# Split float32r projection, paired row statistics, and normalisation shared between ScalarE and VectorE in the ring-pipelined GNN layer

A Trainium2 kernel in raw Bass, reviewed for correctness before it was run.

## The reference

~~~python
import numpy as np
import jax
import jax.numpy as jnp
def _softmax(x, axis=-1):
    return jax.nn.softmax(x, axis=axis)
def _gelu(x):
    return jax.nn.gelu(x, approximate=True)
def _silu(x):
    return jax.nn.silu(x)
def _sigmoid(x):
    return jax.nn.sigmoid(x)
def _layernorm(x, axis=-1, eps=1e-05):
    m = jnp.mean(x, axis=axis, keepdims=True)
    v = jnp.var(x, axis=axis, keepdims=True)
    return (x - m) / jnp.sqrt(v + eps)
def _scatter_add(tgt, idx, src, axis=0):
    return tgt.at[idx].add(src)
def _segment_sum(src, seg, n):
    return jax.ops.segment_sum(src, seg, n)
kernel_name = 'mk_adj_resnorm_d1_adj_r2_a54746'
def setup_inputs(seed: int=0):
    np.random.seed(seed)
    _w = jnp.asarray
    def _rec_inputs():
        import jax
        import jax.numpy as jnp
        _gk = jax.random.key(seed)
        x = -0.001547 + 1.001 * jax.random.normal(jax.random.fold_in(_gk, 1), (64, 128, 128), jnp.float32)
        _w = (1.0 + jnp.arange(128, dtype=jnp.float32)) ** (-0.5)
        _w = _w / _w.mean()
        _pij = jnp.clip(0.015625 * _w[:, None] * _w[None, :], 0.0, 1.0)
        _a = jax.random.uniform(jax.random.fold_in(_gk, 2), (64, 128, 128)) < _pij
        _a = jnp.logical_or(_a, jnp.eye(128, dtype=bool))
        adj = _a.astype(jnp.int32)
        _nm = jnp.ones((64, 128), dtype=bool)
        nodemask = jnp.where(_nm, 1.0, 0.0).astype(jnp.float32)
        return (x, adj, nodemask)
    x, adj, nodemask = _rec_inputs()
    def _L0_gnn_setup():
        import jax, jax.numpy as jnp
        import numpy as np
        D_MODEL = 128
        NUM_REL = 40
        def _direction(x, W, Wg, b, bg, adj, rel_ids):
            h = x @ W.T
            g = h @ Wg.T
            vals = (h[:, :, None, :] + b) * jax.nn.sigmoid(g[:, :, None, :] + bg)
            onehot = (adj[..., None] == rel_ids).astype(h.dtype)
            return jnp.einsum('bnmr,bmrd->bnd', onehot, vals)
        key = jax.random.key(seed)
        ks = jax.random.split(key, 16)
        B, N, d = (2, 256, D_MODEL)
        s = 0.02
        inp = {'node': jax.random.normal(ks[0], (B, N, d), dtype=jnp.float32), 'node_mask': jnp.ones((B, N), dtype=jnp.float32), 'adj_mat': jax.random.randint(ks[1], (B, N, N), 0, 41, dtype=jnp.int32), 'W_fwd': jax.random.normal(ks[2], (d, d), dtype=jnp.float32) * s, 'W_bwd': jax.random.normal(ks[3], (d, d), dtype=jnp.float32) * s, 'W_loop': jax.random.normal(ks[4], (d, d), dtype=jnp.float32) * s, 'Wg_fwd': jax.random.normal(ks[5], (d, d), dtype=jnp.float32) * s, 'Wg_bwd': jax.random.normal(ks[6], (d, d), dtype=jnp.float32) * s, 'Wg_loop': jax.random.normal(ks[7], (d, d), dtype=jnp.float32) * s, 'b_fwd': jax.random.normal(ks[8], (NUM_REL - 1, d), dtype=jnp.float32) * s, 'b_bwd': jax.random.normal(ks[9], (NUM_REL - 1, d), dtype=jnp.float32) * s, 'b_loop': jax.random.normal(ks[10], (1, d), dtype=jnp.float32) * s, 'bg_fwd': jax.random.normal(ks[11], (NUM_REL - 1, d), dtype=jnp.float32) * s, 'bg_bwd': jax.random.normal(ks[12], (NUM_REL - 1, d), dtype=jnp.float32) * s, 'bg_loop': jax.random.normal(ks[13], (1, d), dtype=jnp.float32) * s}
        return inp
    _L0_gnn_all = _L0_gnn_setup()
    _L0_gnn_in = {k: v for k, v in _L0_gnn_all.items() if k in ('W_fwd', 'W_bwd', 'W_loop', 'Wg_fwd', 'Wg_bwd', 'Wg_loop', 'b_fwd', 'b_bwd', 'b_loop', 'bg_fwd', 'bg_bwd', 'bg_loop')}
    del _L0_gnn_all
    return {'x': x, 'adj': adj, 'nodemask': nodemask, 'L0_gnn_W_fwd': _L0_gnn_in['W_fwd'], 'L0_gnn_W_bwd': _L0_gnn_in['W_bwd'], 'L0_gnn_W_loop': _L0_gnn_in['W_loop'], 'L0_gnn_Wg_fwd': _L0_gnn_in['Wg_fwd'], 'L0_gnn_Wg_bwd': _L0_gnn_in['Wg_bwd'], 'L0_gnn_Wg_loop': _L0_gnn_in['Wg_loop'], 'L0_gnn_b_fwd': _L0_gnn_in['b_fwd'], 'L0_gnn_b_bwd': _L0_gnn_in['b_bwd'], 'L0_gnn_b_loop': _L0_gnn_in['b_loop'], 'L0_gnn_bg_fwd': _L0_gnn_in['bg_fwd'], 'L0_gnn_bg_bwd': _L0_gnn_in['bg_bwd'], 'L0_gnn_bg_loop': _L0_gnn_in['bg_loop']}
def reference(x, adj, nodemask, L0_gnn_W_fwd, L0_gnn_W_bwd, L0_gnn_W_loop, L0_gnn_Wg_fwd, L0_gnn_Wg_bwd, L0_gnn_Wg_loop, L0_gnn_b_fwd, L0_gnn_b_bwd, L0_gnn_b_loop, L0_gnn_bg_fwd, L0_gnn_bg_bwd, L0_gnn_bg_loop):
    import jax
    import jax.numpy as jnp
    def _L0_gnn_ref(node, node_mask, adj_mat, W_fwd, W_bwd, W_loop, Wg_fwd, Wg_bwd, Wg_loop, b_fwd, b_bwd, b_loop, bg_fwd, bg_bwd, bg_loop):
        import jax, jax.numpy as jnp
        import numpy as np
        D_MODEL = 128
        NUM_REL = 40
        def _direction(x, W, Wg, b, bg, adj, rel_ids):
            h = x @ W.T
            g = h @ Wg.T
            vals = (h[:, :, None, :] + b) * jax.nn.sigmoid(g[:, :, None, :] + bg)
            onehot = (adj[..., None] == rel_ids).astype(h.dtype)
            return jnp.einsum('bnmr,bmrd->bnd', onehot, vals)
        rels = jnp.arange(2, NUM_REL + 1, dtype=adj_mat.dtype)
        rel1 = jnp.array([1], dtype=adj_mat.dtype)
        adj_t = jnp.swapaxes(adj_mat, -1, -2)
        out = _direction(node, W_fwd, Wg_fwd, b_fwd, bg_fwd, adj_mat, rels)
        out = out + _direction(node, W_bwd, Wg_bwd, b_bwd, bg_bwd, adj_t, rels)
        out = out + _direction(node, W_loop, Wg_loop, b_loop, bg_loop, adj_t, rel1)
        return jax.nn.relu(out)
    x = _layernorm(x + _L0_gnn_ref(x, nodemask, adj, L0_gnn_W_fwd, L0_gnn_W_bwd, L0_gnn_W_loop, L0_gnn_Wg_fwd, L0_gnn_Wg_bwd, L0_gnn_Wg_loop, L0_gnn_b_fwd, L0_gnn_b_bwd, L0_gnn_b_loop, L0_gnn_bg_fwd, L0_gnn_bg_bwd, L0_gnn_bg_loop), axis=-1)
    return x
_drawn_inputs = setup_inputs
def setup_inputs(seed=0):
    import zlib
    import numpy as np
    out = dict(_drawn_inputs(seed))
    spreads = {}
    factors = {'L0_gnn_Wg_loop': 8.0, 'L0_gnn_bg_loop': 41.459}
    for name, (base, spread) in spreads.items():
        noise = np.random.default_rng([zlib.crc32(name.encode()), seed]).standard_normal(out[name].shape)
        drawn = base * np.exp(spread * noise) if base else spread * noise
        out[name] = jnp.asarray(drawn.astype(out[name].dtype))
    for name, factor in factors.items():
        out[name] = (out[name] * factor).astype(out[name].dtype)
    return out
~~~

## The kernel before

This version passed the check below.

~~~python
from contextlib import ExitStack
import numpy as np
import concourse.bass as bass
from concourse import mybir
F32 = mybir.dt.float32
BF16 = mybir.dt.bfloat16
I32 = mybir.dt.int32
U32 = mybir.dt.uint32
ALU = mybir.AluOpType
ACT = mybir.ActivationFunctionType
AX = mybir.AxisListType
B = 64
N = 128
D = 128
R = 39
FIRST_REL = 2
EPS = 1e-5
GB = 4
GROUPS = B // GB
RING = 4
ROUNDS = GROUPS // RING
STORE_LAG = 7
def gnn_resnorm_kernel(nc, x, adj, w_fwd, w_bwd, w_loop, wg_fwd, wg_bwd, wg_loop,
                       b_fwd, b_bwd, b_loop, bg_fwd, bg_bwd, bg_loop, out):
    x_g = x.rearrange("(g b) n d -> g n b d", b=GB)
    adj_g = adj.rearrange("(g b) n m -> g n b m", b=GB)
    out_g = out.rearrange("(g b) n d -> g n b d", b=GB)
    ctx = ExitStack()
    with ctx:
        def sb(name, shape, dt):
            return ctx.enter_context(nc.sbuf_tensor(name, shape, dt))
        def sem(name):
            return ctx.enter_context(nc.semaphore(name))
        def ring_sem(name):
            return [sem(f"{name}{k}") for k in range(RING)]
        ident = sb("ident", [128, 128], F32)
        ones = sb("ones", [128, 128], BF16)
        minus_half = sb("minus_half", [128, GB], F32)
        w_nat = sb("w_nat", [128, 3, D], F32)
        wg_nat = sb("wg_nat", [128, 3, D], F32)
        wgT = sb("wgT", [128, 3, D], F32)
        wcat_loop = sb("wcat_loop", [128, 2, D], F32)
        bias_f = sb("bias_f", [128, 2, D], F32)
        bias_r = sb("bias_r", [128, 2, D], F32)
        bias_p = sb("bias_p", [128, 3, 2, D], BF16)
        bias_s = sb("bias_s", [128, 2, D], F32)
        bias_rows = sb("bias_rows", [128, 2, 2, D], BF16)
        x_sb = sb("x_sb", [128, RING, GB, D], F32)
        adj_sb = sb("adj_sb", [128, RING, GB, N], I32)
        mask = sb("mask", [128, RING, GB, N], F32)
        xT = sb("xT", [128, RING, GB * N], F32)
        gate = sb("gate", [128, 2, GB, D], F32)
        vals = sb("vals", [128, RING, GB, D], F32)
        y = sb("y", [128, RING, GB, D], F32)
        o_sb = sb("o_sb", [128, RING, GB, D], F32)
        bn = sb("bn", [128, RING, GB, 6], F32)
        mean_var = sb("mean_var", [128, RING, GB, 2], F32)
        var_eps = sb("var_eps", [128, RING, GB], F32)
        neg_mean = sb("neg_mean", [128, RING, GB], F32)
        rstd = sb("rstd", [128, RING, GB], F32)
        shift = sb("shift", [128, RING, GB], F32)
        excess = sb("excess", [128, RING, GB, N], BF16)
        row_excess = sb("row_excess", [128, GROUPS], F32)
        row_max = sb("row_max", [128, 1], F32)
        all_max = sb("all_max", [1, 1], F32)
        general = sb("general", [1, 1], I32)
        wcat_dir = sb("wcat_dir", [128, 4, D], F32)
        rel_b = sb("rel_b", [128, R, 2, D], F32)
        rel_bg = sb("rel_bg", [128, R, 2, D], F32)
        rel_id = sb("rel_id", [128, R], F32)
        gx = sb("gx", [128, D], F32)
        gadj = sb("gadj", [128, N], I32)
        gadj_pair = sb("gadj_pair", [128, 2, N], F32)
        gxT = sb("gxT", [128, N], F32)
        gh = sb("gh", [128, 4, D], F32)
        gh_b = sb("gh_b", [128, 2, D], F32)
        gg_b = sb("gg_b", [128, 2, D], F32)
        ggate = sb("ggate", [128, 2, D], F32)
        gvals = sb("gvals", [128, 2, D], F32)
        gmask = sb("gmask", [128, 2, N], F32)
        gy = sb("gy", [128, D], F32)
        gbn = sb("gbn", [128, 6], F32)
        gmv = sb("gmv", [128, 2], F32)
        gve = sb("gve", [128, 1], F32)
        grstd = sb("grstd", [128, 1], F32)
        go = sb("go", [128, D], F32)
        xT_ps = [ctx.enter_context(nc.psum_tensor(f"xT_ps{i}", [128, 512], F32)) for i in range(2)]
        hg_ps = [ctx.enter_context(nc.psum_tensor(f"hg_ps{i}", [128, GB, 2, D], F32)) for i in range(2)]
        sum_ps = [ctx.enter_context(nc.psum_tensor(f"sum_ps{i}", [128, GB, D], F32)) for i in range(2)]
        weights_in = sem("weights_in")
        bias_in = sem("bias_in")
        ident_cleared = sem("ident_cleared")
        ident_ready = sem("ident_ready")
        const_ready = sem("const_ready")
        wT_done = sem("wT_done")
        wT_copied = sem("wT_copied")
        wprod_done = sem("wprod_done")
        wcat_ready = sem("wcat_ready")
        bias_step = sem("bias_step")
        x_in = ring_sem("x_in")
        adj_in = ring_sem("adj_in")
        mask_ready = ring_sem("mask_ready")
        adj_tested = ring_sem("adj_tested")
        xT_done = ring_sem("xT_done")
        xT_ready = ring_sem("xT_ready")
        hg_done = ring_sem("hg_done")
        gate_ready = ring_sem("gate_ready")
        vals_ready = ring_sem("vals_ready")
        sums_done = ring_sem("sums_done")
        y_ready = ring_sem("y_ready")
        bn_done = ring_sem("bn_done")
        stats_ready = ring_sem("stats_ready")
        rstd_step = sem("rstd_step")
        shift_ready = ring_sem("shift_ready")
        o_ready = ring_sem("o_ready")
        stored = ring_sem("stored")
        waits_apart = sem("waits_apart")
        row_max_ready = sem("row_max_ready")
        row_max_T = sem("row_max_T")
        all_max_ready = sem("all_max_ready")
        general_ready = sem("general_ready")
        g_weights_in = sem("g_weights_in")
        g_rel_in = sem("g_rel_in")
        g_rel_id = sem("g_rel_id")
        g_wT_done = sem("g_wT_done")
        g_wT_copied = sem("g_wT_copied")
        g_wprod_done = sem("g_wprod_done")
        g_wcat_ready = sem("g_wcat_ready")
        g_in = sem("g_in")
        g_adj_f = sem("g_adj_f")
        g_T_done = sem("g_T_done")
        g_T_ready = sem("g_T_ready")
        g_h_done = sem("g_h_done")
        g_h_copied = sem("g_h_copied")
        g_loop_gate = sem("g_loop_gate")
        g_loop_vals = sem("g_loop_vals")
        g_loop_sum = sem("g_loop_sum")
        g_biased = sem("g_biased")
        g_h_biased = sem("g_h_biased")
        g_gate = sem("g_gate")
        g_vals = sem("g_vals")
        g_rel_sum = sem("g_rel_sum")
        g_stat = sem("g_stat")
        g_rstd = sem("g_rstd")
        g_o = sem("g_o")
        g_stored = sem("g_stored")
        def run_slots(eng, slot, lag, peeled=1):
            for s in range(peeled * RING):
                slot(s // RING, s % RING)
            with eng.Fori(peeled, ROUNDS) as rnd:
                for k in range(RING):
                    slot(rnd, k)
            for s in range(lag):
                slot(ROUNDS + s // RING, s % RING)
        def at(rnd, k, back):
            q = (k - back) // RING
            if isinstance(rnd, int) and not 0 <= rnd + q < ROUNDS:
                return None
            return (k - back) % RING, (rnd + q if q else rnd)
        def wait(eng, sems, group, unit=1):
            if group is not None:
                k, rnd = group
                eng.wait_ge(sems[k], (rnd + 1) * unit)
        def wait_apart(eng, one, value):
            eng.wait_ge(one, value)
            eng.sem_inc(waits_apart, 1)
        def wait_all_stored(eng):
            for k in range(RING):
                eng.wait_ge(stored[k], 16 * ROUNDS)
        block = ctx.enter_context(nc.Block())
        @block.sync
        def _(sp):
            sp.dma_start(w_nat[:, 0, :], w_loop).then_inc(weights_in, 16)
            sp.dma_start(wg_nat[:, 0, :], wg_loop).then_inc(weights_in, 16)
            sp.dma_start(bias_f[:, 0, :], b_loop.partition_broadcast(128)).then_inc(bias_in, 16)
            sp.dma_start(bias_f[:, 1, :], bg_loop.partition_broadcast(128)).then_inc(bias_in, 16)
            def slot(rnd, k):
                here = at(rnd, k, 0)
                if here is not None:
                    if at(rnd, k, RING) is not None:
                        wait_apart(sp, y_ready[k], rnd)
                    group = rnd * RING + k
                    sp.dma_start(x_sb[:, k, :, :], x_g[group]).then_inc(x_in[k], 16)
                    wait(sp, adj_tested, at(rnd, k, RING))
                    wait(sp, mask_ready, at(rnd, k, RING))
                    sp.dma_start(adj_sb[:, k, :, :], adj_g[group]).then_inc(adj_in[k], 16)
                back = at(rnd, k, STORE_LAG)
                if back is not None:
                    j = back[0]
                    wait_apart(sp, o_ready[j], back[1] + 1)
                    sp.dma_start(out_g[back[1] * RING + j], o_sb[:, j, :, :]).then_inc(stored[j], 16)
            run_slots(sp, slot, STORE_LAG, peeled=2)
            wait_all_stored(sp)
            sp.wait_ge(general_ready, 1)
            with sp.If(sp.value_load(general[0:1, 0:1]) != 0):
                for i, w in ((1, w_fwd), (2, w_bwd)):
                    sp.dma_start(w_nat[:, i, :], w).then_inc(g_weights_in, 16)
                for i, w in ((1, wg_fwd), (2, wg_bwd)):
                    sp.dma_start(wg_nat[:, i, :], w).then_inc(g_weights_in, 16)
                for i, (b, bg) in enumerate(((b_fwd, bg_fwd), (b_bwd, bg_bwd))):
                    sp.dma_start(rel_b[:, :, i, :], b.partition_broadcast(128)).then_inc(g_rel_in, 16)
                    sp.dma_start(rel_bg[:, :, i, :], bg.partition_broadcast(128)).then_inc(g_rel_in, 16)
                with sp.Fori(0, B) as b:
                    sp.dma_start(gx[:, :], x[b]).then_inc(g_in, 16)
                    sp.dma_start(gadj[:, :], adj[b]).then_inc(g_in, 16)
                    sp.wait_ge(g_o, b + 1)
                    sp.dma_start(out[b], go[:, :]).then_inc(g_stored, 16)
                    wait_apart(sp, g_stored, 16 * (b + 1))
        @block.gpsimd
        def _(pool):
            pool.memset(ident[:, :], 0.0).then_inc(ident_cleared, 1)
            pool.memset(ones[:, :], 1.0).then_inc(const_ready, 1)
            pool.memset(minus_half[:, :], -0.5).then_inc(const_ready, 1)
            pool.wait_ge(ident_cleared, 1)
            pool.affine_select(out=ident[:, :], in_=ident[:, :], compare_op=ALU.not_equal, fill=1.0,
                               base=0, pattern=[[-1, 128]], channel_multiplier=1).then_inc(ident_ready, 1)
            pool.wait_ge(const_ready, 2)
            def rstd_of(rnd, k):
                wait_apart(pool, stats_ready[k], rnd + 1)
                pool.tensor_scalar(var_eps[:, k, :], mean_var[:, k, :, 1], EPS, 1.0, ALU.add, ALU.mult)
                pool.tensor_scalar(neg_mean[:, k, :], mean_var[:, k, :, 0], -1.0, 0.0, ALU.mult, ALU.add)\
                    .then_inc(rstd_step, 1)
                step = 2 * (rnd * RING + k)
                pool.wait_ge(rstd_step, step + 1)
                pool.tensor_tensor(rstd[:, k, :], var_eps[:, k, :], minus_half[:, :], ALU.pow)\
                    .then_inc(rstd_step, 1)
                pool.wait_ge(rstd_step, step + 2)
                pool.tensor_tensor(shift[:, k, :], neg_mean[:, k, :], rstd[:, k, :], ALU.mult)\
                    .then_inc(shift_ready[k], 1)
            def slot(rnd, k):
                here = at(rnd, k, 0)
                if here is not None:
                    wait(pool, sums_done, at(rnd, k, RING))
                    wait_apart(pool, adj_in[k], 16 * (rnd + 1))
                    pool.tensor_scalar(mask[:, k, :, :], adj_sb[:, k, :, :], 1.0, 0.0, ALU.mult, ALU.add)\
                        .then_inc(mask_ready[k], 1)
                back = at(rnd, k, 3)
                if back is not None:
                    rstd_of(back[1], back[0])
            run_slots(pool, slot, 3)
            wait_all_stored(pool)
            pool.wait_ge(general_ready, 1)
            with pool.If(pool.value_load(general[0:1, 0:1]) != 0):
                pool.iota(rel_id[:, :], pattern=[[1, R]], base=FIRST_REL, channel_multiplier=0,
                          allow_small_or_imprecise_dtypes=True).then_inc(g_rel_id, 1)
                with pool.Fori(0, B) as b:
                    wait_apart(pool, g_in, 32 * (b + 1))
                    pool.tensor_copy(gadj_pair[:, 1, :], gadj[:, :]).then_inc(g_adj_f, 1)
                    wait_apart(pool, g_stat, 3 * b + 3)
                    pool.tensor_scalar(gve[:, :], gmv[:, 1:2], EPS, 1.0, ALU.add, ALU.mult).then_inc(g_rstd, 1)
                    pool.wait_ge(g_rstd, 2 * b + 1)
                    pool.tensor_tensor(grstd[:, :], gve[:, :], minus_half[:, 0:1], ALU.pow).then_inc(g_rstd, 1)
        @block.tensor
        def _(pe):
            pe.wait_ge(ident_ready, 1)
            pe.wait_ge(weights_in, 32)
            pe.transpose(xT_ps[0][:, 0:128], w_nat[:, 0, :], ident[:, :])
            pe.transpose(xT_ps[0][:, 128:256], wg_nat[:, 0, :], ident[:, :]).then_inc(wT_done, 1)
            pe.wait_ge(wT_copied, 1)
            pe.matmul(xT_ps[1][:, 0:128], w_nat[:, 0, :], wgT[:, 0, :], start=True, stop=True)\
                .then_inc(wprod_done, 1)
            def transpose_x(group, k):
                wait(pe, x_in, group, 16)
                for b in range(GB):
                    t = pe.transpose(xT_ps[k % 2][:, b * N:(b + 1) * N], x_sb[:, k, b, :], ident[:, :])
                t.then_inc(xT_done[k], 1)
            def project(group, k):
                hg = hg_ps[k % 2]
                for b in range(0, GB, 2):
                    pe.matmul(hg[:, b:b + 2, :, :], ones[:, :], bias_rows[:, :, :, :], start=True, stop=True)
                wait(pe, xT_ready, group)
                for b in range(GB):
                    mm = pe.matmul(hg[:, b, :, :], xT[:, k, b * N:(b + 1) * N], wcat_loop[:, :, :],
                                   start=False, stop=True, skip_group_check=True)
                mm.then_inc(hg_done[k], 1)
            def aggregate(group, k):
                wait(pe, mask_ready, group)
                wait(pe, vals_ready, group)
                for b in range(GB):
                    mm = pe.matmul(sum_ps[k % 2][:, b, :], mask[:, k, b, :], vals[:, k, b, :],
                                   start=True, stop=True)
                mm.then_inc(sums_done[k], 1)
            def slot(rnd, k):
                here = at(rnd, k, 0)
                if here is not None:
                    wait(pe, xT_ready, at(rnd, k, 2))
                    transpose_x(here, k)
                back = at(rnd, k, 1)
                if back is not None:
                    if isinstance(rnd, int) and rnd == 0 and k == 1:
                        pe.wait_ge(bias_step, 6)
                        pe.wait_ge(wcat_ready, 1)
                    wait(pe, vals_ready, at(rnd, k, 3))
                    project(back, back[0])
                back = at(rnd, k, 2)
                if back is not None:
                    wait(pe, y_ready, at(rnd, k, 4))
                    aggregate(back, back[0])
            pe.wait_ge(wcat_ready, 1)
            run_slots(pe, slot, 2)
            pe.wait_ge(row_max_ready, 1)
            pe.transpose(xT_ps[0][0:1, 0:128], row_max[:, 0:1], ident[:, :]).then_inc(row_max_T, 1)
            wait_all_stored(pe)
            pe.wait_ge(general_ready, 1)
            with pe.If(pe.value_load(general[0:1, 0:1]) != 0):
                pe.wait_ge(g_weights_in, 64)
                for i in (1, 2):
                    pe.transpose(xT_ps[0][:, (i - 1) * 128:i * 128], w_nat[:, i, :], ident[:, :])
                for i in (1, 2):
                    t = pe.transpose(xT_ps[0][:, (i + 1) * 128:(i + 2) * 128], wg_nat[:, i, :], ident[:, :])
                t.then_inc(g_wT_done, 1)
                pe.wait_ge(g_wT_copied, 1)
                for i in (1, 2):
                    mm = pe.matmul(xT_ps[1][:, (i - 1) * 128:i * 128], w_nat[:, i, :], wgT[:, i, :],
                                   start=True, stop=True)
                mm.then_inc(g_wprod_done, 1)
                pe.wait_ge(g_wcat_ready, 2)
                with pe.Fori(0, B) as b:
                    pe.wait_ge(g_adj_f, b + 1)
                    pe.transpose(xT_ps[0][:, 0:128], gx[:, :], ident[:, :])
                    pe.transpose(xT_ps[0][:, 128:256], gadj_pair[:, 1, :], ident[:, :]).then_inc(g_T_done, 1)
                    pe.wait_ge(g_T_ready, b + 1)
                    pe.matmul(xT_ps[1][:, :], gxT[:, :], wcat_dir[:, :, :], start=True, stop=True)
                    pe.matmul(hg_ps[0][:, 0:2, :, :], ones[:, :], bias_rows[:, :, :, :], start=True, stop=True)
                    pe.matmul(hg_ps[0][:, 0, :, :], gxT[:, :], wcat_loop[:, :, :], start=False, stop=True,
                              skip_group_check=True).then_inc(g_h_done, 1)
                    pe.wait_ge(g_loop_vals, b + 1)
                    pe.matmul(sum_ps[0][:, 0, :], gmask[:, 0, :], gvals[:, 0, :], start=True, stop=False,
                              skip_group_check=True).then_inc(g_loop_sum, 1)
                    with pe.Fori(0, R) as r:
                        pe.wait_ge(g_vals, b * R + r + 1)
                        for i in range(2):
                            mm = pe.matmul(sum_ps[0][:, 0, :], gmask[:, i, :], gvals[:, i, :], start=False,
                                           stop=False, skip_group_check=True)
                        mm.then_inc(g_rel_sum, 1)
        @block.scalar
        def _(act):
            def slot(rnd, k):
                here = at(rnd, k, 0)
                if here is not None:
                    wait(act, adj_in, here, 16)
                    group = rnd * RING + k
                    act.activation(excess[:, k, :, :], adj_sb[:, k, :, :].bitcast(U32), ACT.Relu, bias=-1.0,
                                   accum_out=row_excess[:, bass.ds(group, 1)]).then_inc(adj_tested[k], 1)
                    wait(act, xT_done, here)
                    wait(act, hg_done, at(rnd, k, RING))
                    act.activation(xT[:, k, :], xT_ps[k % 2][:, :], ACT.Copy).then_inc(xT_ready[k], 1)
                back = at(rnd, k, 1)
                if back is not None:
                    j = back[0]
                    wait(act, hg_done, back)
                    wait(act, vals_ready, at(rnd, k, 3))
                    act.activation(gate[:, j % 2, :, :], hg_ps[j % 2][:, :, 1, :], ACT.Sigmoid)\
                        .then_inc(gate_ready[j], 1)
                back = at(rnd, k, 4)
                if back is not None:
                    j = back[0]
                    wait(act, shift_ready, back)
                    wait(act, stored, at(rnd, k, 4 + RING), 16)
                    for b in range(GB):
                        a = act.activation(o_sb[:, j, b, :], y[:, j, b, :], ACT.Identity,
                                           bias=shift[:, j, b:b + 1], scale=rstd[:, j, b:b + 1])
                    a.then_inc(o_ready[j], 1)
            run_slots(act, slot, 4, peeled=2)
            wait_all_stored(act)
            act.wait_ge(general_ready, 1)
            with act.If(act.value_load(general[0:1, 0:1]) != 0):
                with act.Fori(0, B) as b:
                    act.wait_ge(g_h_done, b + 1)
                    act.activation(ggate[:, 0, :], hg_ps[0][:, 0, 1, :], ACT.Sigmoid).then_inc(g_loop_gate, 1)
                    with act.Fori(0, R) as r:
                        act.wait_ge(g_biased, b * R + r + 1)
                        act.activation(ggate[:, :, :], gg_b[:, :, :], ACT.Sigmoid).then_inc(g_gate, 1)
        @block.vector
        def _(dve):
            dve.wait_ge(bias_in, 32)
            dve.tensor_copy(bias_p[:, 0, :, :], bias_f[:, :, :]).then_inc(bias_step, 1)
            dve.wait_ge(bias_step, 1)
            dve.tensor_tensor(bias_r[:, :, :], bias_f[:, :, :], bias_p[:, 0, :, :], ALU.subtract)\
                .then_inc(bias_step, 1)
            dve.wait_ge(bias_step, 2)
            dve.tensor_copy(bias_p[:, 1, :, :], bias_r[:, :, :]).then_inc(bias_step, 1)
            dve.wait_ge(bias_step, 3)
            dve.tensor_tensor(bias_p[:, 2, :, :], bias_r[:, :, :], bias_p[:, 1, :, :], ALU.subtract)\
                .then_inc(bias_step, 1)
            dve.wait_ge(ident_ready, 1)
            dve.wait_ge(bias_step, 4)
            dve.tensor_scalar(bias_s[:, :, :], bias_p[:, 0, :, :], ident[:, 0:1], None, ALU.mult)\
                .then_inc(bias_step, 1)
            dve.wait_ge(bias_step, 5)
            dve.scalar_tensor_tensor(out=bias_r[:, :, :], in0=bias_p[:, 1, :, :], scalar=ident[:, 1:2],
                                     in1=bias_s[:, :, :], op0=ALU.mult, op1=ALU.add).then_inc(bias_step, 1)
            dve.wait_ge(bias_step, 6)
            for b in range(2):
                st = dve.scalar_tensor_tensor(out=bias_rows[:, b, :, :], in0=bias_p[:, 2, :, :],
                                              scalar=ident[:, 2:3], in1=bias_r[:, :, :], op0=ALU.mult,
                                              op1=ALU.add)
            st.then_inc(bias_step, 1)
            dve.wait_ge(wT_done, 1)
            dve.tensor_copy(wgT[:, 0, :], xT_ps[0][:, 128:256]).then_inc(wT_copied, 1)
            dve.tensor_copy(wcat_loop[:, 0, :], xT_ps[0][:, 0:128])
            dve.wait_ge(wprod_done, 1)
            dve.tensor_copy(wcat_loop[:, 1, :], xT_ps[1][:, 0:128]).then_inc(wcat_ready, 1)
            def slot(rnd, k):
                back = at(rnd, k, 1)
                if back is not None:
                    j = back[0]
                    wait(dve, gate_ready, back)
                    wait(dve, sums_done, at(rnd, k, 1 + RING))
                    dve.tensor_tensor(vals[:, j, :, :], hg_ps[j % 2][:, :, 0, :], gate[:, j % 2, :, :], ALU.mult)\
                        .then_inc(vals_ready[j], 1)
                back = at(rnd, k, 2)
                if back is not None:
                    j = back[0]
                    wait(dve, sums_done, back)
                    wait(dve, o_ready, at(rnd, k, 2 + RING))
                    dve.scalar_tensor_tensor(out=y[:, j, :, :], in0=sum_ps[j % 2][:, :, :], scalar=0.0,
                                             in1=x_sb[:, j, :, :], op0=ALU.max, op1=ALU.add)\
                        .then_inc(y_ready[j], 1)
                    wait(dve, y_ready, back)
                    for b in range(GB):
                        st = dve.bn_stats(bn[:, j, b, :], y[:, j, b, :])
                    st.then_inc(bn_done[j], 1)
                    wait_apart(dve, bn_done[j], back[1] + 1)
                    for b in range(GB):
                        st = dve.bn_aggr(mean_var[:, j, b, :], bn[:, j, b, :])
                    st.then_inc(stats_ready[j], 1)
            run_slots(dve, slot, 2, peeled=2)
            wait(dve, adj_tested, (RING - 1, ROUNDS - 1))
            dve.tensor_reduce(row_max[:, :], row_excess[:, :], AX.X, ALU.max).then_inc(row_max_ready, 1)
            dve.wait_ge(row_max_T, 1)
            dve.tensor_reduce(all_max[:, :], xT_ps[0][0:1, 0:128], AX.X, ALU.max).then_inc(all_max_ready, 1)
            dve.wait_ge(all_max_ready, 1)
            dve.tensor_scalar(general[:, :], all_max[:, :], 0.0, None, ALU.is_gt).then_inc(general_ready, 1)
            wait_all_stored(dve)
            dve.wait_ge(general_ready, 1)
            with dve.If(dve.value_load(general[0:1, 0:1]) != 0):
                dve.wait_ge(g_wT_done, 1)
                dve.tensor_copy(wgT[:, 1:3, :], xT_ps[0][:, 256:512].rearrange("p (a d) -> p a d", a=2))\
                    .then_inc(g_wT_copied, 1)
                dve.tensor_copy(wcat_dir[:, 0:2, :], xT_ps[0][:, 0:256].rearrange("p (a d) -> p a d", a=2))\
                    .then_inc(g_wcat_ready, 1)
                dve.wait_ge(g_wprod_done, 1)
                dve.tensor_copy(wcat_dir[:, 2:4, :], xT_ps[1][:, 0:256].rearrange("p (a d) -> p a d", a=2))\
                    .then_inc(g_wcat_ready, 1)
                dve.wait_ge(g_rel_in, 64)
                dve.wait_ge(g_rel_id, 1)
                with dve.Fori(0, B) as b:
                    dve.wait_ge(g_T_done, b + 1)
                    dve.tensor_copy(gxT[:, :], xT_ps[0][:, 0:128])
                    dve.tensor_copy(gadj_pair[:, 0, :], xT_ps[0][:, 128:256]).then_inc(g_T_ready, 1)
                    dve.wait_ge(g_h_done, b + 1)
                    dve.tensor_copy(gh[:, :, :], xT_ps[1][:, :].rearrange("p (a d) -> p a d", a=4))\
                        .then_inc(g_h_copied, 1)
                    dve.tensor_scalar(gmask[:, 0, :], gadj_pair[:, 1, :], 1.0, None, ALU.is_equal)
                    dve.wait_ge(g_loop_gate, b + 1)
                    dve.tensor_tensor(gvals[:, 0, :], hg_ps[0][:, 0, 0, :], ggate[:, 0, :], ALU.mult)\
                        .then_inc(g_loop_vals, 1)
                    dve.wait_ge(g_h_copied, b + 1)
                    dve.wait_ge(g_T_ready, b + 1)
                    wait_apart(dve, g_loop_sum, b + 1)
                    with dve.Fori(0, R) as r:
                        dve.tensor_tensor(gg_b[:, :, :], gh[:, 2:4, :], rel_bg[:, r, :, :], ALU.add)\
                            .then_inc(g_biased, 1)
                        dve.tensor_tensor(gh_b[:, :, :], gh[:, 0:2, :], rel_b[:, r, :, :], ALU.add)\
                            .then_inc(g_h_biased, 1)
                        dve.tensor_scalar(gmask[:, :, :], gadj_pair[:, :, :], rel_id[:, bass.ds(r, 1)], None,
                                          ALU.is_equal)
                        dve.wait_ge(g_gate, b * R + r + 1)
                        dve.wait_ge(g_h_biased, b * R + r + 1)
                        dve.tensor_tensor(gvals[:, :, :], gh_b[:, :, :], ggate[:, :, :], ALU.mult)\
                            .then_inc(g_vals, 1)
                        dve.wait_ge(g_rel_sum, b * R + r + 1)
                    dve.scalar_tensor_tensor(out=gy[:, :], in0=sum_ps[0][:, 0, :], scalar=0.0, in1=gx[:, :],
                                             op0=ALU.max, op1=ALU.add).then_inc(g_stat, 1)
                    dve.wait_ge(g_stat, 3 * b + 1)
                    dve.bn_stats(gbn[:, :], gy[:, :]).then_inc(g_stat, 1)
                    wait_apart(dve, g_stat, 3 * b + 2)
                    dve.bn_aggr(gmv[:, :], gbn[:, :]).then_inc(g_stat, 1)
                    dve.wait_ge(g_rstd, 2 * b + 2)
                    dve.tensor_scalar(go[:, :], gy[:, :], gmv[:, 0:1], grstd[:, 0:1], ALU.subtract, ALU.mult)\
                        .then_inc(g_o, 1)
_INS = ["x", "adj"] + [f"L0_gnn_{p}_{d}" for p in ("W", "Wg", "b", "bg") for d in ("fwd", "bwd", "loop")]
def kernel(**inputs):
    import concourse.bacc as bacc
    from concourse.bass_utils import run_bass_kernel_spmd
    nc = bacc.Bacc("TRN2", target_bir_lowering=False, num_devices=1)
    arrays, args = {}, []
    for name in _INS:
        a = np.ascontiguousarray(inputs[name])
        arrays[f"in_{name}"] = a
        args.append(nc.dram_tensor(f"in_{name}", a.shape, mybir.dt.from_np(a.dtype), kind="ExternalInput").ap())
    out = nc.dram_tensor("out", (B, N, D), F32, kind="ExternalOutput").ap()
    gnn_resnorm_kernel(nc, *args, out)
    result = run_bass_kernel_spmd(nc, [arrays], core_ids=[0])
    return result.results[0]["out"]
~~~

## The change

The change aims to shorten the main pipeline. The fp32 projection becomes three float32r matmuls per batch over a high/low split of both operands: ScalarE writes the rounded `xT_hi`, VectorE writes the residual `xT_lo`, and the weights are split once before the loop. One `bn_stats` now serves two batches, because their rows are interleaved so that the even and odd statistics each belong to one batch, and `bn_aggr` disappears. VectorE takes one of the four normalisations per group from ScalarE, and the small weight and bias loads move to ScalarE's DMA queue.

~~~diff
--- before.py
+++ after.py
@@ -2,8 +2,9 @@
 import numpy as np
 import concourse.bass as bass
 from concourse import mybir
 F32 = mybir.dt.float32
+F32R = mybir.dt.float32r
 BF16 = mybir.dt.bfloat16
 I32 = mybir.dt.int32
 U32 = mybir.dt.uint32
 ALU = mybir.AluOpType
@@ -18,8 +19,9 @@
 GB = 4
 GROUPS = B // GB
 RING = 4
 ROUNDS = GROUPS // RING
+ACT_NORM = 3
 STORE_LAG = 7
 def gnn_resnorm_kernel(nc, x, adj, w_fwd, w_bwd, w_loop, wg_fwd, wg_bwd, wg_loop,
                        b_fwd, b_bwd, b_loop, bg_fwd, bg_bwd, bg_loop, out):
     x_g = x.rearrange("(g b) n d -> g n b d", b=GB)
@@ -39,23 +41,25 @@
         w_nat = sb("w_nat", [128, 3, D], F32)
         wg_nat = sb("wg_nat", [128, 3, D], F32)
         wgT = sb("wgT", [128, 3, D], F32)
         wcat_loop = sb("wcat_loop", [128, 2, D], F32)
+        wcat_hi = sb("wcat_hi", [128, 2, D], F32R)
+        wcat_lo = sb("wcat_lo", [128, 2, D], F32R)
         bias_f = sb("bias_f", [128, 2, D], F32)
         bias_r = sb("bias_r", [128, 2, D], F32)
         bias_p = sb("bias_p", [128, 3, 2, D], BF16)
         bias_s = sb("bias_s", [128, 2, D], F32)
         bias_rows = sb("bias_rows", [128, 2, 2, D], BF16)
         x_sb = sb("x_sb", [128, RING, GB, D], F32)
         adj_sb = sb("adj_sb", [128, RING, GB, N], I32)
         mask = sb("mask", [128, RING, GB, N], F32)
-        xT = sb("xT", [128, RING, GB * N], F32)
+        xT_hi = sb("xT_hi", [128, RING, GB * N], F32R)
+        xT_lo = sb("xT_lo", [128, RING, GB * N], F32R)
         gate = sb("gate", [128, 2, GB, D], F32)
         vals = sb("vals", [128, RING, GB, D], F32)
         y = sb("y", [128, RING, GB, D], F32)
         o_sb = sb("o_sb", [128, RING, GB, D], F32)
-        bn = sb("bn", [128, RING, GB, 6], F32)
-        mean_var = sb("mean_var", [128, RING, GB, 2], F32)
+        stats = sb("stats", [128, RING, GB, 3], F32)
         var_eps = sb("var_eps", [128, RING, GB], F32)
         neg_mean = sb("neg_mean", [128, RING, GB], F32)
         rstd = sb("rstd", [128, RING, GB], F32)
         shift = sb("shift", [128, RING, GB], F32)
@@ -101,19 +105,20 @@
         adj_in = ring_sem("adj_in")
         mask_ready = ring_sem("mask_ready")
         adj_tested = ring_sem("adj_tested")
         xT_done = ring_sem("xT_done")
-        xT_ready = ring_sem("xT_ready")
+        hi_ready = ring_sem("hi_ready")
+        lo_ready = ring_sem("lo_ready")
         hg_done = ring_sem("hg_done")
         gate_ready = ring_sem("gate_ready")
         vals_ready = ring_sem("vals_ready")
         sums_done = ring_sem("sums_done")
         y_ready = ring_sem("y_ready")
-        bn_done = ring_sem("bn_done")
         stats_ready = ring_sem("stats_ready")
         rstd_step = sem("rstd_step")
         shift_ready = ring_sem("shift_ready")
-        o_ready = ring_sem("o_ready")
+        o_ready_act = ring_sem("o_ready_act")
+        o_ready_dve = ring_sem("o_ready_dve")
         stored = ring_sem("stored")
         waits_apart = sem("waits_apart")
         row_max_ready = sem("row_max_ready")
         row_max_T = sem("row_max_T")
@@ -169,12 +174,8 @@
                 eng.wait_ge(stored[k], 16 * ROUNDS)
         block = ctx.enter_context(nc.Block())
         @block.sync
         def _(sp):
-            sp.dma_start(w_nat[:, 0, :], w_loop).then_inc(weights_in, 16)
-            sp.dma_start(wg_nat[:, 0, :], wg_loop).then_inc(weights_in, 16)
-            sp.dma_start(bias_f[:, 0, :], b_loop.partition_broadcast(128)).then_inc(bias_in, 16)
-            sp.dma_start(bias_f[:, 1, :], bg_loop.partition_broadcast(128)).then_inc(bias_in, 16)
             def slot(rnd, k):
                 here = at(rnd, k, 0)
                 if here is not None:
                     if at(rnd, k, RING) is not None:
@@ -186,9 +187,10 @@
                     sp.dma_start(adj_sb[:, k, :, :], adj_g[group]).then_inc(adj_in[k], 16)
                 back = at(rnd, k, STORE_LAG)
                 if back is not None:
                     j = back[0]
-                    wait_apart(sp, o_ready[j], back[1] + 1)
+                    wait_apart(sp, o_ready_act[j], back[1] + 1)
+                    wait_apart(sp, o_ready_dve[j], back[1] + 1)
                     sp.dma_start(out_g[back[1] * RING + j], o_sb[:, j, :, :]).then_inc(stored[j], 16)
             run_slots(sp, slot, STORE_LAG, peeled=2)
             wait_all_stored(sp)
             sp.wait_ge(general_ready, 1)
@@ -216,10 +218,10 @@
                                base=0, pattern=[[-1, 128]], channel_multiplier=1).then_inc(ident_ready, 1)
             pool.wait_ge(const_ready, 2)
             def rstd_of(rnd, k):
                 wait_apart(pool, stats_ready[k], rnd + 1)
-                pool.tensor_scalar(var_eps[:, k, :], mean_var[:, k, :, 1], EPS, 1.0, ALU.add, ALU.mult)
-                pool.tensor_scalar(neg_mean[:, k, :], mean_var[:, k, :, 0], -1.0, 0.0, ALU.mult, ALU.add)\
+                pool.tensor_scalar(var_eps[:, k, :], stats[:, k, :, 2], 1.0 / D, EPS, ALU.mult, ALU.add)
+                pool.tensor_scalar(neg_mean[:, k, :], stats[:, k, :, 1], -1.0, 0.0, ALU.mult, ALU.add)\
                     .then_inc(rstd_step, 1)
                 step = 2 * (rnd * RING + k)
                 pool.wait_ge(rstd_step, step + 1)
                 pool.tensor_tensor(rstd[:, k, :], var_eps[:, k, :], minus_half[:, :], ALU.pow)\
@@ -267,12 +269,13 @@
             def project(group, k):
                 hg = hg_ps[k % 2]
                 for b in range(0, GB, 2):
                     pe.matmul(hg[:, b:b + 2, :, :], ones[:, :], bias_rows[:, :, :, :], start=True, stop=True)
-                wait(pe, xT_ready, group)
+                wait(pe, lo_ready, group)
                 for b in range(GB):
-                    mm = pe.matmul(hg[:, b, :, :], xT[:, k, b * N:(b + 1) * N], wcat_loop[:, :, :],
-                                   start=False, stop=True, skip_group_check=True)
+                    for xT, w in ((xT_hi, wcat_hi), (xT_hi, wcat_lo), (xT_lo, wcat_hi)):
+                        mm = pe.matmul(hg[:, b, :, :], xT[:, k, b * N:(b + 1) * N], w[:, :, :],
+                                       start=False, stop=True, skip_group_check=True)
                 mm.then_inc(hg_done[k], 1)
             def aggregate(group, k):
                 wait(pe, mask_ready, group)
                 wait(pe, vals_ready, group)
@@ -282,15 +285,15 @@
                 mm.then_inc(sums_done[k], 1)
             def slot(rnd, k):
                 here = at(rnd, k, 0)
                 if here is not None:
-                    wait(pe, xT_ready, at(rnd, k, 2))
+                    wait(pe, lo_ready, at(rnd, k, 2))
                     transpose_x(here, k)
                 back = at(rnd, k, 1)
                 if back is not None:
                     if isinstance(rnd, int) and rnd == 0 and k == 1:
-                        pe.wait_ge(bias_step, 6)
-                        pe.wait_ge(wcat_ready, 1)
+                        pe.wait_ge(bias_step, 7)
+                        pe.wait_ge(wcat_ready, 3)
                     wait(pe, vals_ready, at(rnd, k, 3))
                     project(back, back[0])
                 back = at(rnd, k, 2)
                 if back is not None:
@@ -334,8 +337,12 @@
                                            stop=False, skip_group_check=True)
                         mm.then_inc(g_rel_sum, 1)
         @block.scalar
         def _(act):
+            act.dma_start(w_nat[:, 0, :], w_loop).then_inc(weights_in, 16)
+            act.dma_start(wg_nat[:, 0, :], wg_loop).then_inc(weights_in, 16)
+            act.dma_start(bias_f[:, 0, :], b_loop.partition_broadcast(128)).then_inc(bias_in, 16)
+            act.dma_start(bias_f[:, 1, :], bg_loop.partition_broadcast(128)).then_inc(bias_in, 16)
             def slot(rnd, k):
                 here = at(rnd, k, 0)
                 if here is not None:
                     wait(act, adj_in, here, 16)
@@ -343,9 +350,9 @@
                     act.activation(excess[:, k, :, :], adj_sb[:, k, :, :].bitcast(U32), ACT.Relu, bias=-1.0,
                                    accum_out=row_excess[:, bass.ds(group, 1)]).then_inc(adj_tested[k], 1)
                     wait(act, xT_done, here)
                     wait(act, hg_done, at(rnd, k, RING))
-                    act.activation(xT[:, k, :], xT_ps[k % 2][:, :], ACT.Copy).then_inc(xT_ready[k], 1)
+                    act.activation(xT_hi[:, k, :], xT_ps[k % 2][:, :], ACT.Copy).then_inc(hi_ready[k], 1)
                 back = at(rnd, k, 1)
                 if back is not None:
                     j = back[0]
                     wait(act, hg_done, back)
@@ -356,12 +363,12 @@
                 if back is not None:
                     j = back[0]
                     wait(act, shift_ready, back)
                     wait(act, stored, at(rnd, k, 4 + RING), 16)
-                    for b in range(GB):
+                    for b in range(ACT_NORM):
                         a = act.activation(o_sb[:, j, b, :], y[:, j, b, :], ACT.Identity,
                                            bias=shift[:, j, b:b + 1], scale=rstd[:, j, b:b + 1])
-                    a.then_inc(o_ready[j], 1)
+                    a.then_inc(o_ready_act[j], 1)
             run_slots(act, slot, 4, peeled=2)
             wait_all_stored(act)
             act.wait_ge(general_ready, 1)
             with act.If(act.value_load(general[0:1, 0:1]) != 0):
@@ -400,33 +407,52 @@
             dve.tensor_copy(wgT[:, 0, :], xT_ps[0][:, 128:256]).then_inc(wT_copied, 1)
             dve.tensor_copy(wcat_loop[:, 0, :], xT_ps[0][:, 0:128])
             dve.wait_ge(wprod_done, 1)
             dve.tensor_copy(wcat_loop[:, 1, :], xT_ps[1][:, 0:128]).then_inc(wcat_ready, 1)
+            dve.wait_ge(wcat_ready, 1)
+            dve.tensor_copy(wcat_hi[:, :, :], wcat_loop[:, :, :]).then_inc(wcat_ready, 1)
+            dve.wait_ge(wcat_ready, 2)
+            dve.tensor_tensor(wcat_lo[:, :, :], wcat_loop[:, :, :], wcat_hi[:, :, :].bitcast(F32), ALU.subtract)\
+                .then_inc(wcat_ready, 1)
             def slot(rnd, k):
+                here = at(rnd, k, 0)
+                if here is not None:
+                    wait(dve, hg_done, at(rnd, k, RING))
+                    wait(dve, hi_ready, here)
+                    dve.tensor_tensor(xT_lo[:, k, :], xT_ps[k % 2][:, :], xT_hi[:, k, :].bitcast(F32), ALU.subtract)\
+                        .then_inc(lo_ready[k], 1)
                 back = at(rnd, k, 1)
                 if back is not None:
                     j = back[0]
                     wait(dve, gate_ready, back)
                     wait(dve, sums_done, at(rnd, k, 1 + RING))
                     dve.tensor_tensor(vals[:, j, :, :], hg_ps[j % 2][:, :, 0, :], gate[:, j % 2, :, :], ALU.mult)\
                         .then_inc(vals_ready[j], 1)
+                back = at(rnd, k, 4)
+                if back is not None:
+                    j = back[0]
+                    wait_apart(dve, shift_ready[j], back[1] + 1)
+                    if at(rnd, k, 4 + RING) is not None:
+                        wait_apart(dve, stored[j], 16 * back[1])
+                    for b in range(ACT_NORM, GB):
+                        ts = dve.tensor_scalar(o_sb[:, j, b, :], y[:, j, b, :], rstd[:, j, b:b + 1],
+                                               shift[:, j, b:b + 1], ALU.mult, ALU.add)
+                    ts.then_inc(o_ready_dve[j], 1)
                 back = at(rnd, k, 2)
                 if back is not None:
                     j = back[0]
                     wait(dve, sums_done, back)
-                    wait(dve, o_ready, at(rnd, k, 2 + RING))
+                    wait(dve, o_ready_act, at(rnd, k, 2 + RING))
+                    wait(dve, o_ready_dve, at(rnd, k, 2 + RING))
                     dve.scalar_tensor_tensor(out=y[:, j, :, :], in0=sum_ps[j % 2][:, :, :], scalar=0.0,
                                              in1=x_sb[:, j, :, :], op0=ALU.max, op1=ALU.add)\
                         .then_inc(y_ready[j], 1)
                     wait(dve, y_ready, back)
-                    for b in range(GB):
-                        st = dve.bn_stats(bn[:, j, b, :], y[:, j, b, :])
-                    st.then_inc(bn_done[j], 1)
-                    wait_apart(dve, bn_done[j], back[1] + 1)
-                    for b in range(GB):
-                        st = dve.bn_aggr(mean_var[:, j, b, :], bn[:, j, b, :])
+                    for b in range(0, GB, 2):
+                        st = dve.bn_stats(stats[:, j, b:b + 2, :].rearrange("p b s -> p (b s)"),
+                                          y[:, j, b:b + 2, :].rearrange("p b d -> p d b"))
                     st.then_inc(stats_ready[j], 1)
-            run_slots(dve, slot, 2, peeled=2)
+            run_slots(dve, slot, 4, peeled=2)
             wait(dve, adj_tested, (RING - 1, ROUNDS - 1))
             dve.tensor_reduce(row_max[:, :], row_excess[:, :], AX.X, ALU.max).then_inc(row_max_ready, 1)
             dve.wait_ge(row_max_T, 1)
             dve.tensor_reduce(all_max[:, :], xT_ps[0][0:1, 0:128], AX.X, ALU.max).then_inc(all_max_ready, 1)
~~~

## The check

The check is the build for the chip, then a run in the instruction-level simulator with its race detector on. The run must end, and the outputs must be finite and agree with the reference within bounds. The ways it can end:

A. it passes
B. a data race: two accesses to the same memory (SBUF, PSUM or DRAM) that nothing orders, a PSUM bank conflict among them
C. a semaphore race: a wait that different increments can meet, or an increment or clear that is not ordered with a wait and can change what the wait sees
D. deadlock or hang: instructions wait on each other for ever, whether the build finds the cycle, the simulator stops, or the run times out
E. NaN or inf turns up in an output or on the way
F. wrong values: finite, but they differ from the reference by more than the check allows
G. a read of memory that was never written or still holds another tile's data, or an access out of bounds
H. the build refuses the kernel: no space, an operand or instruction that the hardware rules do not allow, or a check of the builder such as low-precision accumulation
I. the chip stops the program with an error

## The review, before the run

Let t be the slot number, `rnd * RING + k`, running over 16 groups.

**xT_ps.** PE writes bank t%2, ScalarE reads it for `xT_hi`, then VectorE reads it for `xT_lo` after `wait(dve, hi_ready, here)`. PE's transpose of t waits `lo_ready` of t-2. That covers ScalarE's read too, through `hi_ready`. The two readers never share the bank at once, because ScalarE's next read uses the other bank. Safe.

**xT_hi, xT_lo.** Both writers wait `hg_done` of t-4. PE issued those matmuls after `lo_ready` of t-4, so VectorE's read of the old `xT_hi` is also ordered. Safe.

**hg_ps.** A `start=True` bias matmul fills each 512-column bank. Then 2 batches × 3 matmuls add with `start=False`. The Trainium skill's page on PSUM says a matmul without the first flag adds where the written-bit is set, and here the bias matmul set it on every column. PE refills after `vals_ready` of t-3. Safe.

**Prelude counts.** `bias_step` receives seven increments, and PE now waits 7. `wcat_ready` receives 1 (loop weights), 2 (hi) and 3 (lo). PE waits 1 before reusing `xT_ps` and 3 before the first projection. VectorE reaches 3 without needing any slot of PE. `weights_in` and `bias_in` still receive 32 each from the ScalarE queue, and both are waited at the full 32.

**o_sb.** ScalarE writes batches 0–2 and VectorE writes batch 3. SP waits both `o_ready_act[j]` and `o_ready_dve[j]`. Before overwriting, VectorE waits `stored[j]` at `16 * back[1]`, which is exactly the stores of all earlier rounds. The guard `at(rnd, k, 4 + RING)` is None in the two peeled rounds and valid from `rnd` = 2.

**y, stats, rstd, shift.** VectorE rewrites `y` after both normalisers of t-6 through the two `o_ready` waits. GpSimd's read of `stats` precedes `shift_ready`, which both normalisers wait on. The next `stats_ready`, and with it the rewrite of `rstd` and `shift`, follows them. Safe.

**Deadlock.** In slot t VectorE needs `hi_ready` t, then `gate_ready` t-1, `shift_ready` t-4 and `sums_done` t-2.
- `hi_ready` t needs PE's transpose, which needs `lo_ready` t-2.
- `gate_ready` t-1 needs `lo_ready` t-1 and `vals_ready` t-3.
- `shift_ready` t-4 comes from GpSimd slot t-1, fed by VectorE slot t-2.
- `sums_done` t-2 needs `vals_ready` t-2, from VectorE slot t-1.
- `stored` t-8 comes from SP slot t-1, fed by slot t-4.

Every edge back to VectorE reaches an earlier slot. The VectorE lag of 4 drains normalisations 12–15 in slots 16–19, and GpSimd drains 13–15 in slots 16–18.

**Shapes and space.** `stats[:, j, b:b+2, :]` flattens to six contiguous values. The two new xT buffers take 8 KiB each per partition, in place of one, and the total stays well below the limit. The eight PSUM banks are unchanged. The general branch still uses the fp32 `wcat_loop`, and no removed name remains in use.

**Numerics.** hi·hi + hi·lo + lo·hi drops only lo·lo. The tensors are declared `F32R`, so their producers write the rounded form, and the residual is taken from the written value through `.bitcast(F32)`. If the write did not round, lo would be zero and the loss would be plain float32r error, small beside a normalised output. The variance M2 × `1.0 / D` + `EPS` matches the biased `jnp.var`.

**Least trusted.** The place is `bn_stats` fed `"p b d -> p d b"`. It needs a two-dimensional free pattern of 256 elements to be accepted. It also needs the six outputs to be count, mean and count × variance for even, then odd, stream positions. The stream is d0b0, d0b1, d1b0, …, so even positions are batch b. The six-wide output and the former `bn_aggr` step fit this reading, but nothing in the code proves it. The next least trusted place is operand checks on the float32r matmul; both operands have that dtype, with 256 moving columns.

A 0.76, B 0.04, C 0.02, D 0.02, E 0.01, F 0.06, G 0.01, H 0.07, I 0.01.

Forecast: A.

## The result

The version passed the check.

## Why

Slots are numbered t = `rnd * RING + k`, 0 to 15 for the 16 groups, with drain slots from 16.

**Two readers of one transpose bank.** PE fills `xT_ps[k % 2]`, ScalarE copies it to `xT_hi`, and VectorE subtracts from it. `wait(dve, hi_ready, here)` places VectorE after ScalarE, and `wait(pe, lo_ready, at(rnd, k, 2))` places PE's next fill of that bank after both. That wait repeats an order PE already has: in slot t-1 it projects group t-2, and `project` waits `lo_ready` of t-2 before its projection matmuls. The same chain covers the tail: PE's transpose of `row_max` into `xT_ps[0]` comes after its own wait on `lo_ready` of slot 14, the last user of bank 0.

**The split operands.** ScalarE and VectorE each wait `hg_done` of t-4 before rewriting their half. Without VectorE's wait, `xT_lo` would have depended on ScalarE's wait through `hi_ready`, which does in fact cover it.

**Weights.** `wcat_ready` counts 1 for `wcat_loop`, 2 for `wcat_hi`, 3 for `wcat_lo`. The first projection's wait of 3 states its need directly, but it is not decisive: `project` also waits `lo_ready` of slot 0 before it reads the split weights, and VectorE writes both halves of the split before its slots begin. The move of the other wait from 6 to 7 is not decisive either: VectorE writes `bias_rows` before it raises `wcat_ready`.

**Drain.** VectorE now normalises group t-4, so `run_slots(dve, slot, 4, peeled=2)` must run slots 16 to 19. With the former 2 it would have stopped at group 13. SP would then have waited for `o_ready_dve[2]` to reach 4 while it stood at 3, for ever.

**Reuse of `o_sb`.** VectorE waits `stored[j]` at `16 * back[1]`. ScalarE's wait gives the same number, (`rnd` - 2 + 1) × 16. In the peeled rounds the guard is None, and no earlier store exists.

**Accumulation.** The bias matmul with `start=True` covers two batches, a full bank. The six later matmuls per bank use `start=False`. A `start=True` on any of them would have dropped the bias or earlier products.

**Row statistics.** `"p b d -> p d b"` puts batch b at even positions and b+1 at odd ones. The pass shows that the build takes this pattern. It also fits a third value of count × variance over 128 elements: were it the variance itself, `1.0 / D` would have made `rstd` about 11 times too large. A swap or mixing of the two batches would have shifted means and scales by several per cent. The bounds are not printed, so that last exclusion is strong but not exact.

**Space.** The ring buffers, `rel_b`, `rel_bg` and the smaller tensors sum to about 177 KiB per partition by count, below the roughly 208 KiB usable. About 109 semaphores are declared, against the 256 on the core, of which some are reserved.

**Not settled.** No run leaves out `xT_lo` or `wcat_lo`, so nothing shows how much the low parts contribute, or whether writing `F32R` rounds at all in the simulator. `adj` holds only 0 and 1, so `general` is 0 and the general branch was built but not run. Whether the change saves time is not shown.

## On a chip

The pass leaves open whether the chip rounds on an `F32R` write and orders the statistics of an interleaved `bn_stats` as the simulator does; nothing shown settles either. The Trainium skill's page on PSUM supports the accumulation scheme from measurements on trn2: the bias matmul sets the written-bits, and later matmuls without the first flag add to them.

## The review in hindsight

The forecast was right. The deciding steps were the chain `hi_ready` to `lo_ready` to PE's next transpose, and the list showing that the waits of VectorE it names for slot t lead back to earlier slots of VectorE. The drain count of slots 16 to 19 closed the likeliest hang.

Naming `bn_stats` as least trusted was fair: the text of the kernel alone did not prove the layout, and the pass now supports it.

Three real gaps remain. The review said the total stays "well below the limit" without a sum; the count is about 177 KiB of about 208, a margin near 31 KiB. It did not count semaphores. It also did not follow the tail, where PE reuses `xT_ps[0]` for `row_max`; the wait on `lo_ready` orders that too. None of these changed the outcome.

## What to carry to other kernels

When a second engine begins to read a buffer that one engine used to read, check that the next write is ordered after every reader; here the wait for reuse moved to the last reader in the chain, from the copy to the subtraction. When a stage with a longer lag joins an engine's loop, recount the drain slots and compare the last increment with the last wait. When a step is split so that one semaphore gains increments, raise every wait that needs the later results.
